# A change to a kernel

A Trainium2 kernel in raw Bass. Each change is traced through the code before it is run; then its result is given, and at the end why.

## The inputs

From the reference program:

~~~python
kernel_name = 'mk_perceiver_d2_seqx_r2_9d626f'
~~~

The reference program's inputs, by name, type and shape:

~~~text
x: float32 [8, 64, 512]
ctx_1024: float32 [8, 1601, 512]
mask_BxS2_bk0: bool [8, 1601]
L0_xattn_wq: float32 [512, 512]
L0_xattn_bq: float32 [512]
L0_xattn_wk: float32 [512, 512]
L0_xattn_bk: float32 [512]
L0_xattn_wv: float32 [512, 512]
L0_xattn_bv: float32 [512]
L0_xattn_wo: float32 [512, 512]
L0_xattn_bo: float32 [512]
L0_attn_Wq: float32 [16, 32, 32]
L0_attn_Wp: float32 [512, 512]
L0_attn_bp: float32 [512]
L0_ffn_gate_w: float32 [64, 512]
L0_ffn_gate_bias: float32 [64]
L0_ffn_Wg: float32 [64, 352, 512]
L0_ffn_Wu: float32 [64, 352, 512]
L0_ffn_Wd: float32 [64, 512, 352]
L0_ffn_Sg: float32 [704, 512]
L0_ffn_Su: float32 [704, 512]
L0_ffn_Sd: float32 [512, 704]
L1_xattn_Wq: float32 [512, 512]
L1_xattn_bq: float32 [512]
L1_xattn_Wkv: float32 [512, 1024]
L1_xattn_bkv: float32 [1024]
L1_xattn_Wo: float32 [512, 512]
L1_xattn_bo: float32 [512]
L1_attn_Wq: float32 [512, 512]
L1_attn_Wk: float32 [512, 512]
L1_attn_Wv: float32 [512, 512]
L1_attn_Wo: float32 [512, 512]
L1_attn_bo: float32 [512]
L1_ffn_rhs: float32 [512, 512]
~~~

## The kernel

This version passes the check below. Parts that the changes do not touch are left out, as marked.

~~~python
from contextlib import ExitStack
import numpy as np
import concourse.bass as bass
from concourse import mybir
F32 = mybir.dt.float32
F32R = mybir.dt.float32r
BF16 = mybir.dt.bfloat16
I32 = mybir.dt.int32
U32 = mybir.dt.uint32
U8 = mybir.dt.uint8
ALU = mybir.AluOpType
ACT = mybir.ActivationFunctionType
AX = mybir.AxisListType
RMAX = bass.bass_isa.ReduceOp.max
P = 128
B, S1, D, S2 = 8, 64, 512, 1601
T = B * S1
NT = T // P
NC = D // P
H, HD = 16, 32
NP = H // 2
E, I, TOPK, NG, TG = 64, 352, 8, 8, 4
NE = E + 2
MAXT = (T * TOPK + E * (P - 1)) // P
NBUF = 4
NCOL = -(-MAXT // NBUF) * NBUF
IJ = [(0, 128), (128, 128), (256, 96)]
KC = [(0, 384), (384, 384), (768, 384), (1152, 449)]
KW = [384, 384, 384, 512]
KN = [384, 384, 384, 450]
KT_N = 13
WGU3_AT = 11384
EPS = 1e-5
NEG = -1e30
ROUND = 12582912.0
# ... lines 36 to 42 stand in the diff
            return ctx.enter_context(nc.sbuf_tensor(name, shape, dt))
        def sem(name):
            return ctx.enter_context(nc.semaphore(name))
        x = sb("x", [P, NT, D])
        xnT = sb("xnT", [P, NC, T])
        zT = xnT[:, :, :].rearrange("p (jj h) t -> p jj h t", jj=2)
        qbd = sb("qbd", [P, NC, B, P])
        z = sb("z", [P, 2, NP, HD])
        ident = sb("ident", [P, P])
        causal = sb("causal", [P, S1])
        halfmask = sb("halfmask", [P, 2])
        bias_c = sb("bias_c", [P, 4, NC])
        bias_r = sb("bias_r", [P, D])
        vbias = sb("vbias", [P, D])
        gbias = sb("gbias", [P, E])
        wbd = sb("wbd", [P, NC, P])
        wsmall = sb("wsmall", [P, NC, HD])
        gatew = sb("gatew", [P, NC, E])
        st = sb("st", [P, NT, 6])
        mv = sb("mv", [P, NT, 2])
        rstd = sb("rstd", [P, NT])
        neg_half = sb("neg_half", [P, NT])
        smx = sb("smx", [P, 2, 16])
        ssum = sb("ssum", [P, 16])
# ... lines 67 to 69 left out
        R0 = sb("R0", [P, 13400])
        S_N = 14200 + NT * D + 4 * NC * D
        with nc.sbuf_tensor("S", [P, S_N], F32) as S:
# ... lines 73 to 75 left out
        slot_at = lambda i: 14200 + NT * D + i * NC * D
        square = lambda v, at, n: v[:, at:at + n * D].rearrange("p (t d) -> p t d", d=D)
# ... lines 78 to 80 left out
        class Arena:
            def __init__(self, region, at=0):
                self.region, self.at = region, at
            def view(self, *dims):
                n = int(np.prod(dims))
                v = self.region[:, self.at:self.at + n]
                self.at += n
                if len(dims) == 1:
                    return v
                names = "abcd"[:len(dims)]
                return v.rearrange(f"p ({' '.join(names)}) -> p {' '.join(names)}",
                                   **{k: d for k, d in zip(names, dims)})
        m = Arena(R1)
        kT = m.view(NC, T)
        v64 = m.view(NT, D)
        s64 = [m.view(NP, 2, S1) for _ in range(2)]
        pT64 = m.view(NP, P)
        ctx0 = m.view(NC, T)
        flat = lambda v: v.rearrange("p a b -> p (a b)")
        m = Arena(R0)
        wgu = [m.view(NC, 2, I) for _ in range(2)]
        wgu.append(Arena(qbd[:, :, :, :].rearrange("p a b c -> p (a b c)")).view(NC, 2, I))
        wgu.append(Arena(R1, WGU3_AT).view(NC, 2, I))
        wdn = [m.view(3, D) for _ in range(3)]
        idle = Arena(flat(xnT[:, :, :]))
        wdn.append(idle.view(3, D))
        xgT = [m.view(NC, P), idle.view(NC, P)]
        xg = [xn[:, k, :] for k in range(NBUF)]
        yrow = [x[:, k, :] for k in range(NBUF)]
# ... lines 110 to 115 left out
        assert m.at <= 13400, m.at
        m = Arena(R1)
# ... lines 118 to 120 left out
        zero512 = m.view(D)
# ... lines 122 to 139 left out
        wnorm = m.view(NT)
        wk = m.view(NT * 8)
        slk = m.view(NT * 8)
        sdiv = m.view(NT * 8)
        smod = m.view(NT * 8)
        tokv = m.view(NT * 8)
        cnt = m.view(E)
        ntile = m.view(E)
        cum = m.view(E)
        base = m.view(E)
        cmp64 = m.view(E)
        oneA = [m.view(8, P) for _ in range(2)]
        eqB = m.view(8, NCOL)
        twoB = [m.view(8, 2, NCOL) for _ in range(2)]
        assert m.at <= 14200, m.at
        iotap = sb("iotap", [P, 1])
        pad_row = sb("pad_row", [P, 1])
        tok_id = sb("tok_id", [P, NT])
        idx_tab = sb("idx_tab", [P, NCOL], I32)
        w_tab = sb("w_tab", [P, NCOL])
        gcol = sb("gcol", [P, NBUF], I32)
        scol = sb("scol", [P, NBUF], I32)
        eot = sb("eot", [P, 2])
        eot_row = sb("eot_row", [1, P], I32)
# ... lines 164 to 169 stand in the diff
            return [region[:, at + NC * k0:at + NC * (k0 + w)].rearrange("p (c k) -> p c k", c=NC)
                    for (k0, _), w in zip(KC, KW)]
        SP = KT_N * P
        ctx_raw, ctx_lo, ctx_hi = chunks(R1, 0), chunks(S_r, 0), chunks(S_r, NC * SP)
        assert WGU3_AT >= NC * (SP + KC[3][0]) and WGU3_AT + NC * 2 * I <= 14200
        qraw, qzero = (R1[:, 2 * NC * SP + i * P:2 * NC * SP + (i + 1) * P] for i in range(2))
        kh = [[sb(f"kh{i}{half}", [P, KN[3]], F32R) for half in "hl"] for i in range(2)]
        qb = [[sb(f"qb{i}{half}", [P, P], F32R) for half in "hl"] for i in range(2)]
        wkv_hi, wkv_lo = ([square(S_r, slot_at(i), NC) for i in ii] for ii in ((0, 2), (1, 3)))
        m = Arena(R0, 13400 - NC * D)
        wq1 = m.view(NC, D)
        pTx = [S[:, 14200 + i * 4 * P:14200 + (i + 1) * 4 * P].rearrange("p (a b) -> p a b", a=4) for i in range(2)]
        mx4 = sb("mx4", [P, 2, 4])
        nmx = sb("nmx", [P, 2])
        rsx = sb("rsx", [P, 2])
        rix = sb("rix", [P, 2])
        m = Arena(R0)
        rhs = m.view(NC, D)
        rabs = m.view(D)
        rscale = m.view(D)
        lscale = m.view(NT)
        linv = m.view(NT)
        rtmp = m.view(NC, D)
        rq = m.view(NC, D // 2).bitcast(BF16)
        lq = m.view(NC, T // 2).bitcast(BF16)
        ld_x = sem("ld_x"); ld_l0kv = sem("ld_l0kv"); ld_l0v = sem("ld_l0v"); ld_l0q = sem("ld_l0q"); ld_l0o = sem("ld_l0o")
        ld_bias = sem("ld_bias"); ld_small = sem("ld_small"); ld_p = sem("ld_p"); ld_boa = sem("ld_boa")
        ld_gate = sem("ld_gate"); ld_sh = sem("ld_sh"); ld_l1q = sem("ld_l1q"); ld_l1o = sem("ld_l1o")
        ld_l1a = sem("ld_l1a"); ld_l1ao = sem("ld_l1ao"); ld_bo1 = sem("ld_bo1"); ld_boa1 = sem("ld_boa1")
        ld_rhs = sem("ld_rhs"); ld_wkv = sem("ld_wkv"); ld_vb1 = sem("ld_vb1")
        consts = sem("consts"); pool_seq = sem("pool_seq"); dve_seq = sem("dve_seq")
        mv_ready = sem("mv_ready"); rstd_ready = sem("rstd_ready"); xn_ready = sem("xn_ready"); xt_made = sem("xt_made"); xT_ready = sem("xT_ready")
        xb_ready = sem("xb_ready"); q_made = sem("q_made"); q_ready = sem("q_ready")
        k_made = sem("k_made"); k_ready = sem("k_ready"); v_made = sem("v_made"); v_ready = sem("v_ready")
        sc_made = sem("sc_made"); sm_ready = sem("sm_ready"); p_ready = sem("p_ready")
        pt_made = sem("pt_made"); pt_act = sem("pt_act"); pt_dve = sem("pt_dve"); pv_made = sem("pv_made")
        z_ready = sem("z_ready"); zt_made = sem("zt_made"); zt_ready = sem("zt_ready")
        pj_made = sem("pj_made"); x_ready = sem("x_ready")
        wbd_ready = sem("wbd_ready"); zpad_set = sem("zpad_set"); rix_ready = sem("rix_ready"); dve_x = sem("dve_x")
        dve_seq3 = sem("dve_seq3"); dve_seq4 = sem("dve_seq4"); pool_seq4 = sem("pool_seq4")
        ff_x = sem("ff_x"); ff_y = sem("ff_y")
        lg_made = sem("lg_made"); lg_exp = sem("lg_exp"); sel_ready = sem("sel_ready"); rank_made = sem("rank_made")
        ab_ready = sem("ab_ready"); tab_made = sem("tab_made"); eot_ready = sem("eot_ready")
        eot_made = sem("eot_made"); tables = sem("tables"); rows_out = sem("rows_out"); acc_out = sem("acc_out")
        sh_g = sem("sh_g"); sh_u = sem("sh_u"); sh_silu = sem("sh_silu"); sh_h = sem("sh_h")
        sh_t = sem("sh_t"); sh_ht = sem("sh_ht"); sh_d = sem("sh_d"); sh_y = sem("sh_y")
# ... lines 216 to 222 stand in the diff
        w_hi = sem("w_hi"); w_lo = sem("w_lo"); hi_ready = sem("hi_ready"); lo_ready = sem("lo_ready"); lo0_ready = sem("lo0_ready")
        pads_set = sem("pads_set"); kx_made = sem("kx_made"); kh_ready = sem("kh_ready"); kl_ready = sem("kl_ready"); vx_made = sem("vx_made"); vx_ready = sem("vx_ready")
        q_taken = sem("q_taken"); qh_set = sem("qh_set"); ql_ready = sem("ql_ready"); sx_made = sem("sx_made"); sx_read = sem("sx_read"); sx_max = sem("sx_max")
        px_ready = sem("px_ready"); ptx_made = sem("ptx_made"); ptx_act = sem("ptx_act"); ptx_dve = sem("ptx_dve")
        pvx_part = sem("pvx_part"); zx_ready = sem("zx_ready")
        ztx_made = sem("ztx_made"); ztx_ready = sem("ztx_ready"); xx_ready = sem("xx_ready")
        rq_ready = sem("rq_ready"); lq_made = sem("lq_made"); lq_ready = sem("lq_ready")
        ff_made = sem("ff_made"); rabs_ready = sem("rabs_ready"); rmax_ready = sem("rmax_ready"); out_done = sem("out_done")
        pj1_made = sem("pj1_made")
        class Chain:
            def __init__(self, eng, s):
                self.eng, self.s, self.n = eng, s, 0
            def __call__(self, ins):
                ins.then_inc(self.s, 1)
                self.n += 1
                self.eng.wait_ge(self.s, self.n)
        def count(eng, value):
            return value if isinstance(value, int) else eng.snap(eng.to_reg(value))
        def ln_dve(dve, link, n):
            for t in range(NT):
                last = nc.vector.bn_stats(st[:, t, :], x[:, t, :])
            link(last)
            for t in range(NT):
                last = nc.vector.bn_aggr(mv[:, t, :], st[:, t, :])
            link(last)
            nc.vector.tensor_scalar(rstd[:, :], mv[:, :, 1], EPS, None, ALU.add).then_inc(mv_ready, 1)
# ... lines 249 to 273 left out
        def q_dve(dve, L, bias, bank=4):
            for dc in range(NC):
                dve.wait_ge(q_made, NC * L + dc + 1)
                src = PS[:, bank + dc, :].rearrange("p (b q) -> p b q", b=B)
                for h in range(2):
                    dst = qbd[:, dc, :, h * S1:(h + 1) * S1]
                    if bias is None:
                        last = nc.vector.tensor_scalar(dst, src, halfmask[:, h:h + 1], None, ALU.mult)
                    else:
                        last = nc.vector.tensor_scalar(dst, src, bias_c[:, bias, dc:dc + 1], halfmask[:, h:h + 1],
                                                       ALU.add, ALU.mult)
                last.then_inc(q_ready, 1)
        def att_pe(pe, L, wo):
# ... lines 287 to 301 left out
            for t in range(NT):
# ... lines 303 to 313 left out
                for m in range(NP):
                    for par in range(2):
                        v0 = (2 * (m % 4) + m // 4) * 64
                        last = nc.tensor.matmul(PS[:, 6 + par, m * 64:(m + 1) * 64],
                                                pT64[64 * par:64 * par + 64, m, :],
                                                v64[64 * par:64 * par + 64, t, v0:v0 + 64],
# ... lines 320 to 356 left out
        def att_dve(dve, link, L, masked, between=()):
            def pre(t):
# ... lines 359 to 361 left out
                if masked:
                    link(nc.vector.tensor_tensor(s, src, causal[:, :].unsqueeze(1).unsqueeze(1)
                                                 .to_broadcast([P, NP, 2, S1]), ALU.add))
# ... lines 365 to 370 left out
            for t in range(NT):
# ... lines 372 to 375 left out
                link(nc.vector.tensor_reduce(ssum[:, :].rearrange("p (a b) -> p a b", a=NP), s64[t % 2],
                                             AX.X, ALU.add))
# ... lines 378 to 393 left out
                nc.vector.tensor_tensor(x[:, t, :], x[:, t, :], PS[:, 5, :], ALU.add).then_inc(x_ready, 1)
            dve.wait_ge(x_ready, (L + 1) * NT)
        XB = [1, 2, 4]
        def add_out_bias(pool, n, after):
            pool.wait_ge(xn_ready, NT * after)
            nc.gpsimd.tensor_tensor(x[:, :, :], x[:, :, :],
                                    bias_r[:, :].unsqueeze(1).to_broadcast([P, NT, D]), ALU.add).then_inc(xb_ready, 1)
        with nc.Block() as block:
            @block.sync
            def _(sp):
# ... lines 404 to 408 left out
                sp.dma_start(vbias[:, :], a["l0_bv"].to_broadcast([P, D])).then_inc(ld_bias, 16)
                sp.dma_start(slot[0][:, :, :], a["l0_wq"]).then_inc(ld_l0q, 16)
                sp.dma_start(bias_r[:, :], a["l0_bo"].to_broadcast([P, D])).then_inc(ld_bias, 16)
                sp.dma_start(slot[3][:, :, :], a["l0_wo"]).then_inc(ld_l0o, 16)
                sp.dma_start(wsmall[:, :, :], a["l0a_wq"]).then_inc(ld_small, 16)
                sp.dma_start(gatew[:, :, :], a["gate_w"]).then_inc(ld_gate, 16)
                sp.dma_start(gbias[:, :], a["gate_b"].to_broadcast([P, E])).then_inc(ld_gate, 16)
                for k in range(2):
                    sp.dma_start(wgu[k], a["w_gu"][E + k]).then_inc(ld_sh, 16)
                    sp.dma_start(wdn[k][:, 0:2, :], a["w_dna"][E + k]).then_inc(ld_sh, 16)
                    sp.dma_start(wdn[k][0:96, 2, :], a["w_dnb"][E + k]).then_inc(ld_sh, 16)
                sp.wait_ge(k_made, NC)
                sp.dma_start(slot[1][:, :, :], a["l0a_wp"]).then_inc(ld_p, 16)
                sp.wait_ge(xb_ready, 1)
                sp.dma_start(bias_r[:, :], a["l0a_bp"].to_broadcast([P, D])).then_inc(ld_boa, 16)
                sp.wait_ge(v_ready, NT)
                sp.dma_start(vbias[:, :], a["l1_bv"].to_broadcast([P, D])).then_inc(ld_vb1, 16)
                sp.dma_start(mask8[:, :], a["mask"][0:1, :].to_broadcast([P, S2])).then_inc(mask_ld, 16)
                for i in range(2):
                    sp.wait_ge(pj_made, NT * (2 - i))
                    sp.dma_start(slot[1 + 2 * i][:, :, :], a["l1_wkv"][:, :, i * D:(i + 1) * D]).then_inc(ld_wkv, 16)
                sp.wait_ge(consts, 1)
                sp.wait_ge(xn_ready, 3 * NT)
# ... lines 432 to 440 stand in the diff
                link(nc.gpsimd.memset(neg_half[:, :], -0.5))
                link(nc.gpsimd.memset(ident[:, :], 0.0))
                link(nc.gpsimd.affine_select(out=ident[:, :], in_=ident[:, :], compare_op=ALU.not_equal, fill=1.0,
                                             base=0, pattern=[[-1, P]], channel_multiplier=1))
                link(nc.gpsimd.memset(causal[:, :], 0.0))
                for h in range(2):
                    r = slice(64 * h, 64 * h + 64)
                    link(nc.gpsimd.affine_select(out=causal[r, :], in_=causal[r, :], compare_op=ALU.is_ge, fill=NEG,
                                                 base=0, pattern=[[-1, S1]], channel_multiplier=1))
                for g in range(4):
                    r = slice(32 * g, 32 * g + 32)
                    link(nc.gpsimd.memset(halfmask[r, 0:1], 1.0 - g % 2))
                    link(nc.gpsimd.memset(halfmask[r, 1:2], float(g % 2)))
                link(nc.gpsimd.memset(wbd[:, :, :], 0.0))
                link(nc.gpsimd.iota(iotap[:, :], [[0, 1]], base=0, channel_multiplier=1,
                                    allow_small_or_imprecise_dtypes=True))
                link(nc.gpsimd.iota(pad_row[:, :], [[0, 1]], base=T, channel_multiplier=1,
                                    allow_small_or_imprecise_dtypes=True))
                link(nc.gpsimd.iota(tok_id[:, :], [[P, NT]], base=-T, channel_multiplier=1,
                                    allow_small_or_imprecise_dtypes=True))
                nc.gpsimd.memset(eot[:, :], 0.0).then_inc(consts, 1)
                ln_pool(pool, 0)
                pool.wait_ge(ld_small, 16)
# ... lines 464 to 480 left out
                nc.gpsimd.memset(zero512, 0.0).then_inc(zpad_set, 1)
            @block.tensor
            def _(pe):
# ... lines 484 to 537 left out
                def shared_out(k):
# ... lines 539 to 542 left out
                    for j, (i0, n) in enumerate(IJ):
# ... lines 544 to 548 left out
                    for j, (i0, n) in enumerate(IJ):
# ... lines 550 to 624 left out
            def _(dve):
# ... lines 626 to 629 left out
                for t in range(NT):
                    dve.wait_ge(v_made, t + 1)
                    nc.vector.tensor_tensor(v64[:, t, :], PS[:, 4 + t, :], vbias[:, :], ALU.add).then_inc(v_ready, 1)
# ... lines 633 to 655 left out
                def shared_add(t):
                    dve.wait_ge(sh_d, 2 * t + 2)
                    nc.vector.tensor_tensor(x[:, t, :], x[:, t, :], PS[:, 7, :], ALU.add).then_inc(sh_y, 1)
# ... lines 659 to 662 left out
                link(nc.vector.tensor_scalar(fl(scores), fl(scores), 1.0, None, ALU.add))
                link(nc.vector.reciprocal(fl(scores), fl(scores)))
                link(nc.vector.tensor_tensor(choice, scores, gbias[:, :].unsqueeze(1).to_broadcast([P, NT, E]), ALU.add))
# ... lines 666 to 669 left out
                link(nc.vector.tensor_tensor(gsum, srt[:, :, :, 0], srt[:, :, :, 1], ALU.add))
# ... lines 671 to 696 left out
                nc.vector.tensor_reduce(sel, eq.rearrange("p a k e -> p a e k"), AX.X, ALU.add).then_inc(sel_ready, 1)
# ... lines 698 to 702 left out
                link(nc.vector.tensor_reduce(wsum, tmp64, AX.X, ALU.add))
                link(nc.vector.tensor_scalar(wsum, wsum, 1e-20, None, ALU.add))
# ... lines 705 to 708 left out
                link(nc.vector.tensor_reduce(wk, eqtf, AX.X, ALU.add))
# ... lines 710 to 712 left out
                for j in range(1, T // P):
                    link(nc.vector.scalar_tensor_tensor(out=ntile, in0=cnt, scalar=float(j * P), in1=ntile,
                                                        op0=ALU.is_gt, op1=ALU.add))
                link(nc.vector.memset(base, 0.0))
                link(nc.vector.tensor_tensor_scan(cum, ntile, base, 0.0, ALU.add, ALU.add))
                link(nc.vector.tensor_tensor(base, cum, ntile, ALU.subtract))
                link(nc.vector.tensor_scalar(base, base, float(P), None, ALU.mult))
                link(nc.vector.tensor_tensor(slotm, PS[:, 0, 0:NT * E].rearrange("p (a b) -> p a b", a=NT),
                                             base.unsqueeze(1).to_broadcast([P, NT, E]), ALU.add))
                link(nc.vector.tensor_scalar(cmp64, cum, iotap[:, 0:1], None, ALU.is_le))
                link(nc.vector.tensor_reduce(eot[:, 0:1], cmp64, AX.X, ALU.add))
# ... lines 724 to 728 left out
                link(nc.vector.tensor_reduce(slk, eqtf, AX.X, ALU.add))
                link(nc.vector.tensor_scalar(sdiv, slk, 1.0 / P, -63.5 / P, ALU.mult, ALU.add))
                link(nc.vector.tensor_scalar(sdiv, sdiv, ROUND, None, ALU.add))
                link(nc.vector.tensor_scalar(sdiv, sdiv, -ROUND, None, ALU.add))
                link(nc.vector.scalar_tensor_tensor(out=smod, in0=sdiv, scalar=-float(P), in1=slk,
                                                    op0=ALU.mult, op1=ALU.add))
# ... lines 735 to 747 left out
                                            smod[:, k8].unsqueeze(2).to_broadcast([P, 8, P]), ALU.is_equal)
                    link(nc.vector.tensor_tensor(eqB, iota128[:, 0:NCOL].unsqueeze(1).to_broadcast([P, 8, NCOL]),
                                                 sdiv[:, k8].unsqueeze(2).to_broadcast([P, 8, NCOL]), ALU.is_equal))
                    nc.vector.tensor_tensor(twoB[t % 2][:, :, 0, :], eqB,
                                            tokv[:, k8].unsqueeze(2).to_broadcast([P, 8, NCOL]), ALU.mult)
                    nc.vector.tensor_tensor(twoB[t % 2][:, :, 1, :], eqB,
                                            wk[:, k8].unsqueeze(2).to_broadcast([P, 8, NCOL]),
                                            ALU.mult).then_inc(ab_ready, 1)
                dve.wait_ge(eot_made, 1)
                nc.vector.tensor_copy(eot_row[:, :], PS[0:1, 0, 0:P])
                link(nc.vector.tensor_scalar(wsum[:, 0:1], cum[:, E - 1:E], 1.0 / NBUF, 0.5 - 0.5 / NBUF,
                                             ALU.mult, ALU.add))
                link(nc.vector.tensor_scalar(wsum[:, 0:1], wsum[:, 0:1], ROUND, None, ALU.add))
                link(nc.vector.tensor_scalar(wsum[:, 0:1], wsum[:, 0:1], -ROUND - 2.0, None, ALU.add))
                nc.vector.tensor_copy(n_iter[:, :], wsum[0:1, 0:1])
                dve.wait_ge(tab_made, NT)
                nc.vector.tensor_scalar(idx_tab[:, :], PS[:, 1, 0:NCOL], pad_row[:, 0:1], None, ALU.add)
                nc.vector.tensor_copy(w_tab[:, :], PS[:, 1, NCOL:2 * NCOL]).then_inc(tables, 1)
                shared_add(3)
                dve.wait_ge(tables, 1)
                dve.wait_ge(sh_y, NT)
        def iterations(eng):
            return eng.value_load(n_iter[0:1, 0:1], min_val=T * TOPK // P // NBUF - 2, max_val=NCOL // NBUF - 2) + 2
        def tile_before(r, k):
# ... lines 772 to 784 stand in the diff
        SLOTS = [[[words(slot) for slot in step] for step in half] for half in SLOTS]
        PRE = [words(text) for text in PRE]
        PRE_MADE = [w for part in PRE for w in part if w[0] != "s"]
        MADE = [[w for step in half for slot in step for w in slot if w[0] != "s"] for half in SLOTS]
        AT = [sum(len(q) for q in MADE[:dc]) for dc in range(4)]
        GROUPS = [(dc, w) for dc in range(4) for w in MADE[dc]]
        assert len(GROUPS) % 2 == 0 and PRE_MADE[-2:] == MADE[3][-2:] and len(PRE_MADE) == len(MADE[3])
        KTS = [[kt for kt in range(KT_N) if kt // 4 == tg] for tg in range(4)]
        rows = lambda kt: min(P, S2 - kt * P)
        plan = lambda b, dc: PRE_MADE if isinstance(b, int) and b < 0 else MADE[dc]
        group_of = lambda b, dc, w: AT[dc] + plan(b, dc).index(w)
        bank_of = lambda b, dc, w: 6 + group_of(b, dc, w) % 2
        chunk_of = lambda w: w[1] if w[0] == "k" else min(w[1] // 3, 3)
        key_half = lambda b, dc: 4 * b + dc + 1
        value_unit = lambda b, dc: 2 * b + (2 if dc == 3 else 1)
        def xattn_sync(sp):
            def load_ctx(b, bv):
                for c, (k0, n) in enumerate(KC):
                    sp.wait_ge(kx_made, 4 * (4 * b - 1) + c + 1)
                    sp.dma_start(ctx_raw[c][:, :, 0:n],
                                 a["ctxT"][bv, :, :, k0:k0 + n].rearrange("e p c k -> (e p) c k")
                                 ).then_inc(ctx_ld[c], 16)
            sp.wait_ge(mask_set, 1)
            sp.dma_start(mask8[:, :], a["mask"][1:2, :].to_broadcast([P, S2])).then_inc(mask_ld, 16)
            load_ctx(1, slice(1, 2))
            with sp.Fori(2, B) as b:
                sp.wait_ge(ld_l1q, 16)
                sp.wait_ge(mask_set, b)
                sp.dma_start(mask8[:, :], a["mask"][bass.ds(b, 1), :].to_broadcast([P, S2])).then_inc(mask_ld, 16)
                load_ctx(b, bass.ds(b, 1))
# ... lines 815 to 822 left out
            sp.dma_start(bias_r[:, :], a["l1a_bo"].to_broadcast([P, D])).then_inc(ld_boa1, 16)
# ... lines 824 to 830 left out
        def xattn_pool(pool):
# ... lines 832 to 836 left out
            def take_q(b, dc, bv):
                hi, lo = qb[dc % 2]
                nc.gpsimd.tensor_copy(qraw[:, :].unsqueeze(1) if not isinstance(bv, int) else qraw[:, :],
                                      qbd[:, dc, bv, :]).then_inc(q_taken, 1)
                pool.wait_ge(q_taken, 4 * b + dc + 1)
                nc.gpsimd.tensor_tensor(hi[:, :], qraw[:, :], qzero[:, :], ALU.add).then_inc(qh_set, 1)
# ... lines 843 to 855 left out
            with pool.Fori(1, B) as b:
                pool.wait_ge(q_ready, 3 * NC)
                pool.wait_ge(sx_made, 32 * b - 8)
                take_q(b, 0, bass.ds(b, 1))
                for c in range(4):
                    ctx_rest(b, c)
                for dc in (1, 2, 3):
                    pool.wait_ge(sx_made, 32 * b + 8 * (dc - 1))
                    take_q(b, dc, bass.ds(b, 1))
        def xattn_pe(pe):
            def group(b, dc, w):
                kind, i = w
                at, bank, made = group_of(b, dc, w), bank_of(b, dc, w), plan(b, dc)
# ... lines 869 to 876 left out
                if not (made is PRE_MADE and made.index(w) < 2):
                    dc2, (kind2, i2) = (dc, made[made.index(w) - 2]) if made is PRE_MADE else GROUPS[at - 2]
                    b2 = b if at >= 2 else b - 1
# ... lines 880 to 883 left out
                if kind == "k":
# ... lines 885 to 893 left out
                else:
                    f0, k0 = (0 if dc == 3 else 256), i * P - KC[need][0]
                    for cc in range(NC):
                        for w3, x3 in ((wkv_hi, ctx_hi), (wkv_hi, ctx_lo), (wkv_lo, ctx_hi)):
                            last = nc.tensor.matmul(PS[:, bank, 0:256], x3[need][:, cc, k0:k0 + P],
# ... lines 899 to 902 left out
            def score(b, dc, c):
# ... lines 904 to 907 left out
                if not (isinstance(b, int) and b < 0 and c == 0):
                    pe.wait_ge(sx_read, 8 * h + 2 * c)
                (qh, ql), (kh_, kl_) = qb[(dc + 1) % 2], kh[c % 2]
                for q3, k3 in ((qh, kh_), (qh, kl_), (ql, kh_)):
                    for p in range(2):
                        r = 64 * p
                        last = nc.tensor.matmul(PS[:, p, 0:n], q3[r:r + 64, :], k3[r:r + 64, 0:n],
                                                start=(q3 is qh and k3 is kh_), stop=(q3 is ql))
# ... lines 916 to 922 left out
            def turn_p(b, dc, p, tg):
                if tg == 0:
                    pe.wait_ge(px_ready, 2 * (4 * b + dc) + p + 1)
                for i, kt in enumerate(KTS[tg]):
# ... lines 927 to 930 left out
            def pv(b, dc, p, tg):
# ... lines 932 to 937 left out
                for i, kt in enumerate(KTS[tg]):
# ... lines 939 to 1006 left out
        def xattn_act(act):
# ... lines 1008 to 1021 left out
            def half(b, dc, bv, more=True):
                h = 4 * b + dc
                fetch = dc == 2 and not isinstance(b, int)
# ... lines 1025 to 1059 left out
            with act.Fori(0, B - 1) as b:
                for dc in range(4):
                    half(b, dc, bass.ds(S1 * b, S1))
            for dc in range(3):
                half(B - 1, dc, slice(T - S1, T))
            half(B - 1, 3, slice(T - S1, T), more=False)
        def xattn_dve(dve):
            link = Chain(dve, dve_seq3)
            seq = dve_x
            def v_out(b, dc, i):
                n, hf = rows(i), 0 if dc == 3 else 1
                dve.wait_ge(vx_made, KT_N * value_unit(b, dc) + i + 1)
                nc.vector.tensor_tensor(vx[hf][0:n, i, :], PS[0:n, bank_of(b, dc, ("v", i)), 0:256],
                                        vbias[0:n, hf * 256:hf * 256 + 256], ALU.add).then_inc(vx_ready, 1)
            def key_low(b, dc, c):
# ... lines 1075 to 1077 left out
                nc.vector.scalar_tensor_tensor(out=lo[:, 0:n], in0=PS[:, bank_of(b, dc, ("k", c)), 0:n],
                                               scalar=bias_c[:, 3, f:f + 1], in1=hi[:, 0:n].bitcast(F32),
                                               op0=ALU.add, op1=ALU.subtract).then_inc(kl_ready, 1)
            def masked(b, dc, c):
                h, (k0, n) = key_half(b, dc), KC[c]
                for p in range(2):
# ... lines 1084 to 1086 left out
                    nc.vector.tensor_tensor_reduce(out=sx[2 * ((dc + 1) % 2) + p][:, k0:k0 + n], in0=PS[:, p, 0:n],
                                                   in1=maskadd[:, k0:k0 + n], scale=1.0, scalar=-3e38, op0=ALU.add,
# ... lines 1089 to 1102 left out
            def project_out(t):
                dve.wait_ge(xb_ready, 3)
                dve.wait_ge(pj1_made, t + 1)
                nc.vector.tensor_tensor(x[:, t, :], x[:, t, :], PS[:, 6 + t % 2, :], ALU.add).then_inc(xx_ready, 1)
# ... lines 1107 to 1121 left out
                        nc.vector.tensor_copy(pTx[1][0:n, :, :].rearrange("p a b -> p (a b)")[:, 0:w],
                                              PS[0:n, 3, 0:w]).then_inc(ptx_dve, 1)
                        for w in share[1 + tg // 2]:
                            token(b, dc, w)
                        if not more and tg == 1:
                            project_out(p)
                        if not more and tg == 3 and p == 1:
                            project_out(2)
                    dve.wait_ge(rix_ready, n2 + 1)
                    dve.wait_ge(pvx_part, 4 * n2 + 4)
                    for q in range(2):
                        r = slice(64 * q, 64 * q + 64)
                        ins = nc.vector.tensor_scalar(z[r, hf, j, :], PS[r, 4, q * HD:(q + 1) * HD],
                                                      rix[r, p:p + 1], None, ALU.mult)
                    ins.then_inc(zx_ready, 1)
                    for w in share[3]:
                        token(b, dc, w)
            nc.vector.memset(rix[:, :], 0.0).then_inc(zx_ready, 1)
            for c in (2, 3):
                n = KC[c][1]
                dve.wait_ge(hi_ready, c + 1)
                nc.vector.tensor_tensor(ctx_lo[c][:, :, 0:n], ctx_raw[c][:, :, 0:n],
                                        ctx_hi[c][:, :, 0:n].bitcast(F32), ALU.subtract).then_inc(lo0_ready, 1)
            set_mask(1)
# ... lines 1146 to 1152 stand in the diff
            for w in PRE[1]:
                token(-1, 3, w)
            with dve.Fori(0, B - 1) as b:
                for dc in range(4):
                    half(b, dc)
            for dc in range(3):
                half(B - 1, dc)
            half(B - 1, 3, more=False)
            project_out(NT - 1)
            dve.wait_ge(xx_ready, NT)
        with nc.Block() as block:
            @block.sync
            def _(sp):
                def load(r, k):
                    i = NBUF * r + k
                    e = sp.value_load(eot_row[0:1, column(r, k)], min_val=0, max_val=E - 1)
                    ev = bass.ds(e, 1)
                    if not isinstance(r, int):
                        sp.wait_ge(u_made, i - NBUF + 1)
                    sp.dma_start(wgu[k].rearrange("p c g i -> p (c g i)"),
                                 a["w_gu2"][ev, :, :].rearrange("e p n -> (e p) n")).then_inc(w_gu[k], 16)
                    if not isinstance(r, int):
                        sp.wait_ge(y_made, i - NBUF + 1)
                    sp.dma_start(wdn[k][:, 0:2, :].rearrange("p c n -> p (c n)"),
                                 a["w_dna2"][ev, :, :].rearrange("e p n -> (e p) n")).then_inc(w_dn[k], 16)
                    sp.dma_start(wdn[k][0:96, 2, :],
                                 a["w_dnb"][ev, :, :].rearrange("e p n -> (e p) n")).then_inc(w_dn[k], 16)
                n = iterations(sp)
# ... lines 1181 to 1187 stand in the diff
                for c, (k0, w) in enumerate(KC):
                    sp.dma_start(ctx_raw[c][:, :, 0:w], a["ctxT"][0, :, :, k0:k0 + w]).then_inc(ctx_ld[c], 16)
# ... lines 1190 to 1197 stand in the diff
                def gather(r, k):
                    i = NBUF * r + k
                    pool.wait_ge(tables, 1)
                    if not (isinstance(r, int) and r == 0):
                        pool.wait_ge(xg_made, i - NBUF + 1)
                    nc.gpsimd.tensor_copy(gcol[:, k:k + 1], idx_tab[:, column(r, k)]).then_inc(gcol_set, 1)
                    col_set = count(pool, i + 1)
                    pool.wait_ge(tables, 1)
                    pool.wait_ge(gcol_set, col_set)
                    pool.indirect_dma_start(out=xg[k], out_offset=None, in_=xrow,
                                            in_offset=bass.IndirectOffsetOnAxis(ap=gcol[:, k:k + 1], axis=0)
# ... lines 1209 to 1224 stand in the diff
                for i in range(2):
                    rest(wkv_lo[i], slot[1 + 2 * i], wkv_hi[i], w_lo, w_hi, i + 1)
                for k in range(NBUF):
                    gather(1, k)
                    scatter(0, k)
                with pool.Fori(2, n) as r:
                    for k in range(NBUF):
                        gather(r, k)
                        scatter(r - 1, k)
                for k in range(NBUF):
                    scatter(n - 1, k)
                    if k in (1, 2):
                        ctx_rest(0, k - 1)
                pool.wait_ge(hi_ready, 4)
                xattn_pool(pool)
            @block.tensor
            def _(pe):
                def after_first(r, k):
                    return not (isinstance(r, int) and r == 0 and k == 0)
                def rows_t(r, k):
                    pe.wait_ge(xg_loaded[k], 16 * (r + 1))
                    if after_first(r, k):
                        pe.wait_ge(xg_ready, NBUF * r + k)
# ... lines 1248 to 1250 left out
                def gate_up(r, k, gu):
                    i = NBUF * r + k
                    if gu == 0:
                        pe.wait_ge(xg_ready, i + 1)
# ... lines 1255 to 1261 left out
                def hidden_t(r, k):
# ... lines 1263 to 1266 left out
                    for j, (i0, w) in enumerate(IJ):
                        last = nc.tensor.transpose(PS[0:w, 2, j * P:(j + 1) * P], hid[:, i0:i0 + w], ident[:, :])
                    last.then_inc(ht_made, 1)
                def down(r, k):
# ... lines 1271 to 1273 left out
                    if after_first(r, k):
                        pe.wait_ge(y_ready, i)
                    for j, (i0, w) in enumerate(IJ):
                        last = nc.tensor.matmul(PS[:, 3, :], hT[0:w, j, :], wdn[k][0:w, j, :],
                                                start=(j == 0), stop=(j == 2))
                    last.then_inc(y_made, 1)
# ... lines 1280 to 1289 left out
                n = iterations(pe)
                pe.wait_ge(tables, 1)
                rows_t(0, 0)
                for k in range(NBUF):
                    step(0, k)
                with pe.Fori(1, n - 1) as r:
                    for k in range(NBUF):
                        step(r, k)
                for k in range(NBUF):
                    step(n - 1, k, more=k < NBUF - 1)
                hidden_t(n - 1, NBUF - 1)
                down(n - 1, NBUF - 1)
                xattn_pe(pe)
            @block.scalar
            def _(act):
                def rows_copy(r, k):
                    act.wait_ge(xg_made, NBUF * r + k + 1)
                    nc.scalar.copy(xgT[k % 2].rearrange("p a b -> p (a b)"), PS[:, 4, :]).then_inc(xg_ready, 1)
                def silu(r, k):
                    i = NBUF * r + k
                    act.wait_ge(g_made, i + 1)
                    if not (isinstance(i, int) and i == 0):
                        act.wait_ge(h_ready, i)
                    nc.scalar.activation(act_g, PS[:, 0, 0:I], ACT.Silu).then_inc(silu_ready, 1)
# ... lines 1314 to 1323 stand in the diff
                    if more:
                        rows_copy(*tile_after(r, k))
                    if not (isinstance(r, int) and r == 0 and k == 0):
                        rows_out_copy(*tile_before(r, k))
                n = iterations(act)
                act.wait_ge(ld_wkv, 32)
                for i in range(2):
                    nc.scalar.copy(wkv_hi[i], slot[1 + 2 * i][:, :, :]).then_inc(w_hi, 1)
                act.wait_ge(tables, 1)
                rows_copy(0, 0)
                for r in range(2):
                    for k in range(NBUF):
                        step(r, k)
                with act.Fori(2, n - 1) as r:
                    for k in range(NBUF):
                        step(r, k)
                for k in range(NBUF):
                    step(n - 1, k, more=k < NBUF - 1)
                    if k in (1, 2):
                        ctx_high(0, k - 1)
                rows_out_copy(n - 1, NBUF - 1)
                act.wait_ge(u_made, NBUF * n)
                xattn_act(act)
            @block.vector
            def _(dve):
                def mul(r, k):
# ... lines 1350 to 1352 left out
                    if not (isinstance(i, int) and i == 0):
                        dve.wait_ge(ht_made, i)
                    nc.vector.tensor_tensor(hid, act_g, PS[:, 1, 0:I], ALU.mult).then_inc(h_ready, 1)
                def hidden_copy(r, k):
                    i = NBUF * r + k
                    dve.wait_ge(ht_made, i + 1)
                    if not (isinstance(i, int) and i == 0):
                        dve.wait_ge(y_made, i)
# ... lines 1361 to 1374 left out
        with nc.Block() as block:
# ... lines 1376 to 1438 left out
            def _(dve):
# ... lines 1440 to 1450 left out
                def rhs_rounded():
                    link(nc.vector.tensor_tensor(rtmp, rhs, rabs.unsqueeze(1).to_broadcast([P, NC, D]), ALU.mult))
                    link(nc.vector.tensor_scalar(rtmp, rtmp, ROUND, None, ALU.add))
                def rhs_integers():
                    nc.vector.tensor_scalar(rq, rtmp, -ROUND, None, ALU.add).then_inc(rq_ready, 1)
# ... lines 1456 to 1461 left out
                for t in range(NT):
                    last = nc.vector.tensor_scalar(xn[:, t, :], xn[:, t, :], linv[:, t:t + 1], ROUND,
                                                   ALU.mult, ALU.add)
                link(last)
                for t in range(NT):
                    nc.vector.tensor_scalar(xn[:, t, :], xn[:, t, :], -ROUND, None, ALU.add).then_inc(lq_made, 1)
                for t in range(NT):
# ... lines 1469 to 1472 left out
                    nc.vector.tensor_tensor(x[:, t, :], x[:, t, :], rtmp[:, t, :], ALU.add).then_inc(ff_x, 1)
# ... lines 1474 to 1479 left out
def kernel(**inputs):
# ... lines 1481 to 1484 left out
    col = lambda b: b.reshape(NC, P).T
    row = lambda b: b.reshape(1, -1)
    ctxT = g["ctx_1024"].transpose(0, 2, 1)
    gate = _np.concatenate([g["L0_ffn_Wg"], g["L0_ffn_Sg"].reshape(2, I, D)])
    up = _np.concatenate([g["L0_ffn_Wu"], g["L0_ffn_Su"].reshape(2, I, D)])
    down = _np.concatenate([g["L0_ffn_Wd"], g["L0_ffn_Sd"].reshape(D, 2, I).transpose(1, 0, 2)]).transpose(0, 2, 1)
    gu = _np.stack([gate, up], axis=1).reshape(NE, 2, I, NC, P).transpose(0, 4, 3, 1, 2)
    laid = {
        "x": g["x"].reshape(NT, P, D).transpose(1, 0, 2),
        "ctx0": ctxT[:, :, :S1].reshape(B, NC, P, S1).transpose(2, 1, 0, 3).reshape(P, NC, T),
# ... lines 1495 to 1499 left out
        "bias_c": _np.stack([col(g["L0_xattn_bq"]), col(g["L0_xattn_bk"]), col(g["L1_xattn_bq"]),
                             col(g["L1_xattn_bkv"][:D])], axis=1),
        "l0a_wq": g["L0_attn_Wq"].reshape(NC, 4, HD, HD).transpose(1, 3, 0, 2).reshape(P, NC, HD),
        "l0a_wp": _heads64(g["L0_attn_Wp"].T), "l0a_bp": row(g["L0_attn_bp"]),
        "gate_w": _lin(g["L0_ffn_gate_w"].T), "gate_b": row(g["L0_ffn_gate_bias"]),
        "w_gu2": gu.reshape(NE, P, NC * 2 * I),
        "w_dna2": down[:, :2 * P].reshape(NE, 2, P, D).transpose(0, 2, 1, 3).reshape(NE, P, 2 * D),
        "w_dnb": down[:, 2 * P:],
        "l1_wq": _lin(g["L1_xattn_Wq"]), "l1_wkv": _lin(g["L1_xattn_Wkv"]), "l1_bv": row(g["L1_xattn_bkv"][D:]),
        "l1_wo": _heads(g["L1_xattn_Wo"]), "l1_bo": row(g["L1_xattn_bo"]),
        "l1a_wq": _lin(g["L1_attn_Wq"].T), "l1a_wk": _lin(g["L1_attn_Wk"].T), "l1a_wv": _lin(g["L1_attn_Wv"].T),
        "l1a_wo": _heads64(g["L1_attn_Wo"].T), "l1a_bo": row(g["L1_attn_bo"]),
# ... lines 1512 to 1515 left out
    for name, v in laid.items():
        v = _np.ascontiguousarray(v)
        arrays[f"in_{name}"] = v
        args[name] = nc.dram_tensor(f"in_{name}", v.shape, mybir.dt.from_np(v.dtype), kind="ExternalInput").ap()
    args["w_gu"] = args["w_gu2"].rearrange("e p (c g i) -> e p c g i", c=NC, g=2)
    args["w_dna"] = args["w_dna2"].rearrange("e p (c n) -> e p c n", c=2)
    y = nc.dram_tensor("out_0", (T, D), F32, kind="ExternalOutput").ap()
    perceiver(nc, args, y)
    r = _run(nc, [arrays], core_ids=[0])
    return r.results[0]["out_0"].reshape(B, S1, D)
~~~

## The check

Each version is built for the chip and then run in the instruction-level simulator with its race detector on. The run must end, and the outputs must be finite and agree with the reference within bounds. A version can fail by a data race, a semaphore race, a deadlock, NaN or inf, wrong values, a read of memory that it has not written, or a refusal by the build. The simulator fills memory that was never written with NaN and refuses most reads of bytes that still belong to an earlier tile.

## Change 1, to the kernel above

~~~diff
--- before.py
+++ after.py
@@ -36,7 +36,7 @@
 SC = float(HD) ** -0.5
 ROUTED_SCALE = 2.5
 def perceiver(nc, a, out):
-    acc = nc.dram_tensor("moe_acc", (T + P, D), F32, kind="Internal").ap()
+    acc = [nc.dram_tensor(f"moe_acc{i}", (T + P, D), F32, kind="Internal").ap() for i in range(2)]
     xrow = nc.dram_tensor("moe_rows", (T + P, D), F32, kind="Internal").ap()
     with ExitStack() as ctx:
         def sb(name, shape, dt=F32):
@@ -164,6 +164,7 @@
         n_iter = sb("n_iter", [1, 1], I32)
         m = Arena(R0)
         vx = [m.view(KT_N, D // 2) for _ in range(2)]
+        x_odd = Arena(R0, m.at).view(NT, D)
         sx = [m.view(S2) for _ in range(4)]
         assert m.at <= 13400, m.at
         def chunks(region, at):
@@ -216,7 +217,7 @@
         w_gu = [sem(f"w_gu{k}") for k in range(NBUF)]; w_dn = [sem(f"w_dn{k}") for k in range(NBUF)]; g_made = sem("g_made"); u_made = sem("u_made")
         silu_ready = sem("silu_ready"); h_ready = sem("h_ready"); ht_made = sem("ht_made")
         ht_ready = sem("ht_ready"); xg_loaded = [sem(f"xg_loaded{k}") for k in range(NBUF)]; xg_made = sem("xg_made")
-        xg_ready = sem("xg_ready"); y_made = sem("y_made"); y_ready = sem("y_ready"); y_added = sem("y_added")
+        xg_ready = sem("xg_ready"); y_made = sem("y_made"); y_ready = sem("y_ready"); y_added = [sem(f"y_added{i}") for i in range(2)]
         gcol_set = sem("gcol_set"); scol_set = sem("scol_set"); acc_in = sem("acc_in")
         ctx_ld = [sem(f"ctx_ld{c}") for c in range(4)]
         mask_ld = sem("mask_ld"); mask_set = sem("mask_set")
@@ -432,9 +433,11 @@
                 sp.wait_ge(zpad_set, 1)
                 sp.dma_start(xrow[0:T, :].rearrange("(t p) d -> p t d", p=P), xn[:, :, :]).then_inc(rows_out, 16)
                 sp.dma_start(xrow[T:T + P, :], zero512).then_inc(rows_out, 16)
-                sp.dma_start(acc[T:T + P, :], zero512).then_inc(acc_out, 16)
+                sp.dma_start(acc[0][T:T + P, :], zero512).then_inc(acc_out, 16)
+                for t in range(NT + 1):
+                    sp.dma_start(acc[1][t * P:(t + 1) * P, :], zero512).then_inc(acc_out, 16)
                 sp.wait_ge(rows_out, 32)
-                sp.wait_ge(acc_out, 16)
+                sp.wait_ge(acc_out, 16 * (NT + 2))
             @block.gpsimd
             def _(pool):
                 link = Chain(pool, pool_seq)
@@ -772,13 +775,15 @@
             return (r, k - 1) if k else (r - 1, NBUF - 1)
         def tile_after(r, k):
             return (r, k + 1) if k < NBUF - 1 else (r + 1, 0)
+        def scatters_before(r, k):
+            return NBUF // 2 * r + k // 2
         def column(r, k):
             return slice(NBUF * r + k, NBUF * r + k + 1) if isinstance(r, int) else bass.ds(NBUF * r + k, 1)
         SLOTS = [
             (("k0 v0", "v1 s0 k1", "v2", "s1 k2"), ("v3", "v4 s2 k3", "v5", "s3 v6")),
             (("k0 v7", "v8 s0 k1", "v9", "s1 k2"), ("v10", "v11 s2 k3", "", "s3 v12")),
             (("k0 k1", "s0 k2", "s1 k3", ""), ("", "s2", "", "s3")),
-            (("k0 v0 v1", "v2 s0 v3", "k1 v4", "s1 v5 v6"), ("k2 v7", "v8 s2 v9", "k3 v10", "v11 s3 v12")),
+            (("v0 v1 k0", "v2 s0 v3", "k1 v4", "s1 v5 v6"), ("k2 v7", "v8 s2 v9", "k3 v10", "v11 s3 v12")),
         ]
         PRE = ["k0 v0 v1 v2 k1 v3 v4 v5 v6 v7 v8", "s0 k2 v9 s1 k3 v10 s2 v11 s3 v12"]
         words = lambda text: [(w[0], int(w[1:])) for w in text.split()]
@@ -1146,7 +1151,10 @@
             dve.wait_ge(ld_vb1, 16)
             for w in PRE[0]:
                 token(-1, 3, w)
-            dve.wait_ge(acc_in, 16)
+            dve.wait_ge(acc_in, 32)
+            for t in range(NT):
+                last = nc.vector.tensor_tensor(x[:, t, :], x[:, t, :], x_odd[:, t, :], ALU.add)
+            link(last)
             ln_dve(dve, link, 3)
             xt_copy(dve, nc.vector.tensor_copy, 3, (1, 3))
             q_dve(dve, 2, 2, bank=0)
@@ -1181,7 +1189,7 @@
                 for k in range(NBUF):
                     load(0, k)
                     if k == 0:
-                        sp.dma_start(acc[0:T, :].rearrange("(t p) d -> p t d", p=P), x[:, :, :]).then_inc(acc_out, 16)
+                        sp.dma_start(acc[0][0:T, :].rearrange("(t p) d -> p t d", p=P), x[:, :, :]).then_inc(acc_out, 16)
                 with sp.Fori(1, n) as r:
                     for k in range(NBUF):
                         load(r, k)
@@ -1190,8 +1198,9 @@
                 sp.wait_ge(y_made, NBUF * n)
                 sp.dma_start(wq1, a["l1_wq"]).then_inc(ld_l1q, 16)
                 sp.dma_start(bias_r[:, :], a["l1_bo"].to_broadcast([P, D])).then_inc(ld_bo1, 16)
-                sp.wait_ge(y_added, 16 * NBUF * n)
-                sp.dma_start(x[:, :, :], acc[0:T, :].rearrange("(t p) d -> p t d", p=P)).then_inc(acc_in, 16)
+                for i, dst in enumerate((x[:, :, :], x_odd)):
+                    sp.wait_ge(y_added[i], 16 * (NBUF // 2) * n)
+                    sp.dma_start(dst, acc[i][0:T, :].rearrange("(t p) d -> p t d", p=P)).then_inc(acc_in, 16)
                 xattn_sync(sp)
             @block.gpsimd
             def _(pool):
@@ -1209,16 +1218,17 @@
                                             ).then_inc(xg_loaded[k], 16)
                 def scatter(r, k):
                     i = NBUF * r + k
-                    pool.wait_ge(acc_out, 32)
+                    pool.wait_ge(acc_out, 16 * (NT + 3))
                     pool.wait_ge(y_ready, i + 1)
-                    if not (isinstance(i, int) and i == 0):
-                        pool.wait_ge(y_added, 16 * i)
+                    if not (isinstance(r, int) and r == 0 and k < 2):
+                        pool.wait_ge(y_added[k % 2], 16 * scatters_before(r, k))
                     nc.gpsimd.tensor_copy(scol[:, k:k + 1], idx_tab[:, column(r, k)]).then_inc(scol_set, 1)
                     col_set = count(pool, i + 1)
                     pool.wait_ge(tables, 1)
                     pool.wait_ge(scol_set, col_set)
-                    pool.indirect_dma_start(out=acc, out_offset=bass.IndirectOffsetOnAxis(ap=scol[:, k:k + 1], axis=0),
-                                            in_=yrow[k], in_offset=None, compute_op=ALU.add).then_inc(y_added, 16)
+                    pool.indirect_dma_start(out=acc[k % 2],
+                                            out_offset=bass.IndirectOffsetOnAxis(ap=scol[:, k:k + 1], axis=0),
+                                            in_=yrow[k], in_offset=None, compute_op=ALU.add).then_inc(y_added[k % 2], 16)
                 n = iterations(pool)
                 for k in range(NBUF):
                     gather(0, k)
@@ -1314,10 +1324,10 @@
                 def rows_out_copy(r, k):
                     i = NBUF * r + k
                     if isinstance(i, int) and i == 0:
-                        act.wait_ge(acc_out, 32)
+                        act.wait_ge(acc_out, 16 * (NT + 3))
                     act.wait_ge(y_made, i + 1)
                     if not (isinstance(r, int) and r == 0):
-                        act.wait_ge(y_added, 16 * (i - NBUF + 1))
+                        act.wait_ge(y_added[k % 2], 16 * (scatters_before(r - 1, k) + 1))
                     nc.scalar.activation(yrow[k], PS[:, 3, :], ACT.Copy, scale=w_tab[:, column(r, k)]).then_inc(y_ready, 1)
                 def step(r, k, more=True):
                     silu(r, k)
~~~

### Trace

1. Hunks in order.
 - `acc` becomes two DRAM tensors `moe_acc0` and `moe_acc1`.
 - `x_odd` is a new view in R0 after `vx`.
 - `y_added` becomes two semaphores.
 - Block 1, sync: pad rows of `acc[0]` and all five blocks of `acc[1]` are zeroed; the `acc_out` wait rises.
 - `scatters_before` is new, and the first slot of half 3 becomes `v0 v1 k0`.
 - `xattn_dve` waits `acc_in` 32, adds `x_odd` into `x`, then links.
 - Sync block 2 writes `acc[0]` from `x`, and two DMAs read the two sums back.
 - `scatter` on Pool and `rows_out_copy` on ACT use the parity semaphores.

2. `acc_out` totals. NT = 512/128 = 4. Block 1 issues one DMA for `acc[0][T:T+P, :]` and `for t in range(NT + 1)`, five DMAs, so 6 × 16 = 96, and the wait is 16 × (NT + 2) = 96. The five blocks cover rows 0 to 639, all T + P rows of `acc[1]`. Block 2 adds one more, total 112 = 16 × (NT + 3), which both Pool and ACT await. Each wait equals the full issued total, so no partial DMA count can meet it. Nothing of `acc[1]` is added to before it is zeroed.

3. `x_odd` space. `vx` takes 2 × 13 × 256 = 6656 words, so `x_odd` is R0[6656:8704]. `Arena(R0, m.at)` does not advance `m`, so `sx` still ends at 6656 + 4 × 1601 = 13060, below 13400. `wq1` starts at 13400 − 2048 = 11352, clear of `x_odd`. The two `wgu` tiles take 5632 words, and `wdn[0]` and `wdn[1]` are 5632:7168 and 7168:8704. Does the `x_odd` load overwrite weights in use? `sp.wait_ge(y_made, NBUF * n)` precedes it, and `down` was the last reader. Closed.

4. `x_odd` against `sx[0]` (6656:8257) and `sx[1]` (8257:9858). `masked` writes those for half −1, where (3+1)%2 = 0. `PRE[0]` holds only k and v words; every s word is in `PRE[1]`, which DVE runs after the adds and `link(last)`. The v words of `PRE[0]` write `vx[0]`, words 0:3328. The overlap is ordered.

5. The DVE add. All operands are F32 SBUF views [128, 512], legal for VectorE. `acc_in` receives two DMAs, total 32, and the wait is 32. The four adds are followed by a completion wait on the last before `ln_dve` reads `x`; the Trainium skill's PSUM page calls the VectorE queue strict FIFO. Closed for this reader.

6. Parity counts in `scatter`. `scatters_before(r, k)` = 2r + k//2. At (0,0) and (0,1) there is no wait. At (0,2) it is 1, so `y_added[0]` ≥ 16. At (0,3), `y_added[1]` ≥ 16. At (5,2) it is 11, so 176, exactly the even scatters already issued. At (n−1,3) it is 2n−1. Each accumulator has one accumulate DMA in flight at most, which meets the DMA page's rule about accumulates on the same bytes. `scol[:, k:k+1]` is rewritten only after scatter (r−1,k), of the same parity, completed.

7. ACT's reuse of `yrow[k]`. `rows_out_copy(r, k)` waits `scatters_before(r - 1, k) + 1` scatters. For (1,0) this is 1, scatter (0,0). For (1,3) it is 2, scatters (0,1) and (0,3). For (n−1,3) it is 2(n−2)+2 = 2n−2, which includes (n−2,3). Correct for reuse inside the loop.

8. Slot order. MADE[3] still has 17 words and ends in v11, v12; the lengths 11, 10, 4, 17 total 42, so the assert holds and bank parity is unchanged. Could v0 read ctx chunk 0 before it is ready, if the readiness wait hangs on k0? Lines 869-876 that hold this wait are left out. The printed order already puts v3, `chunk_of` 1, before k1, so a wait tied to k words alone would not have served that order either. The deciding lines are absent and the verdict does not rest on this.

9. The read-back in sync. The loop is:
 `for i, dst in enumerate((x[:, :, :], x_odd)):` with `sp.wait_ge(y_added[i], 16 * (NBUF // 2) * n)` and then the DMA into `dst`. Trip i = 0 waits only `y_added[0]` ≥ 32n, then writes all of `x[:, :, :]`. Trip i = 1 waits `y_added[1]` ≥ 32n, then writes `x_odd`. The totals 2n per parity are right. The question is who still uses `x` when trip 0 issues.

10. `yrow = [x[:, k, :] for k in range(NBUF)]`, so `yrow[1]` and `yrow[3]` are x[:, 1, :] and x[:, 3, :], the sources of the odd scatters. The last events are: ACT `rows_out_copy(n-1, 2)` with `y_ready` 4n−1; Pool scatter (n−1,2) into `acc[0]`, raising `y_added[0]` to 32n; ACT `rows_out_copy(n - 1, NBUF - 1)`, which writes `yrow[3]` and brings `y_ready` to 4n; Pool scatter (n−1,3), which reads `yrow[3]` and raises `y_added[1]` to 32n.

11. Does another wait on sync cover it? `y_made` ≥ 4n marks the final PE `down`, which comes before the ACT copy into `yrow[3]`, not after. The intervening `wq1` and `bias_r` DMAs carry no wait from ACT or Pool. `y_added[0]` = 32n implies only that `y_ready` reached 4n−1. Thus the write of x[:, 3, :] by the `acc[0]` read-back is unordered both with ACT's write of the last `yrow[3]` and with scatter (n−1,3)'s DMA read. The former single wait at 16 × NBUF × n covered every scatter; the split lost that for trip 0. DMA queue order gives nothing between the read-back on sync and scatter (n−1,3) on Pool: the DMA page says that nothing orders DMAs across the 16 engines except completion semaphores.

12. Weighing. Space, totals, in-loop reuse and DVE ordering hold. The slot reorder stays partly unseen. The missing edge in step 11 exists for every n and on every schedule, and concerns the same SBUF bytes with two writers and a reader. If timing went badly, values would also be wrong, but the race detector should meet the unordered access first. The forecast is a data race on x[:, 3, :] between the first read-back DMA and the trailing odd scatter or ACT copy.

Verdict before the run: it fails with a data race (chance of passing: 4 in 100).

### Result

The version failed with a data race.

~~~text
RaceCondition: Single-core race (core 0)
WRITE(x) without proper synchronization with prior op WRITE(x) which is Activation instruction #271, but this WRITE is only synchronized with Activation instructions through #270. The current op is SDMA packets on HWDGE queue of SP (qSPDynamicHW) engines 0,1,2,3,4,5,6,7,8,9,10,11,12,13,14,15 (#231 on engine 0).
Prior Instruction I-5285 : ACT Activation out=[dt.float32@x_set+1536:[[2048, 128], [1, 512]]] in=[dt.float32@PS_set+1536:[[4096, 128], [1, 512]], 0, dt.float32@w_tab_set:R[Activation_tmp_5283][[96, 128], [1, 1]], 0] func=ActivationFunctionType.Copy  update:S[y_ready]++1
Current Instruction I-1858 :  SP DMACopy wait:S[y_added0]>=R[SP_tmp_1855] out=[dt.float32@x_set:[[2048, 128], [512, 4], [1, 512]]] in=[dt.float32@moe_acc0_set:[[512, 128], [65536, 4], [1, 512]]] queue=qSPDynamicHW mode=Copy oob_is_err=True cce_op=AluOpType.bypass single_packet=False ant_dge_precooked=True  update:S[acc_in]+=16
~~~

## Trying a fix

Step 11 of the trace found this fault. In the message, Activation #271 is the prior `rows_out_copy` write at `x_set+1536`, which is `x[:, 3, :]`; the current SP DMA reads `moe_acc0` into all of `x` and waits only `y_added0`. Both parity totals must precede the write of `x`.

~~~diff
--- before.py
+++ after.py
@@ -1199,6 +1199,7 @@
                 sp.dma_start(wq1, a["l1_wq"]).then_inc(ld_l1q, 16)
                 sp.dma_start(bias_r[:, :], a["l1_bo"].to_broadcast([P, D])).then_inc(ld_bo1, 16)
+                for i in range(2):
+                    sp.wait_ge(y_added[i], 16 * (NBUF // 2) * n)
                 for i, dst in enumerate((x[:, :, :], x_odd)):
-                    sp.wait_ge(y_added[i], 16 * (NBUF // 2) * n)
                     sp.dma_start(dst, acc[i][0:T, :].rearrange("(t p) d -> p t d", p=P)).then_inc(acc_in, 16)
                 xattn_sync(sp)
~~~

After both waits of 32n, every scatter has read its `yrow` and every ACT copy behind `y_ready` has finished, so neither read-back meets a user of `x`. The totals are unchanged and Pool issues all scatters without waiting on `acc_in`, so no deadlock arises. Remaining risk: the first race hid everything later, including the `x_odd` overlap with `sx` and the reorder to `v0 v1 k0`, whose readiness waits stand in left-out lines. That risk looks modest. Chance of passing: 84 in 100.

The patched version passed the check.

The run confirms that both parity totals before either read-back end the reported race, and the check found no second fault; the patched version was not run on a chip. The patch cures the fault. It gives up the overlap of the `acc[0]` read-back with the last odd scatter, while the two accumulators stay. The run did not test the move to `v0 v1 k0` alone.

## Why change 1 failed

The deciding rule comes from the code's wait counts: a write of a whole buffer has to be ordered after the last use of each slice. The Trainium skill's DMA page adds that nothing orders DMAs across the 16 engines, and that the ordering a kernel author has is the completion semaphore. Before the change, the single `y_added` wait at 16 × NBUF × n covered every scatter.

On a chip (not run), a late ACT copy could overwrite the sum read back, or an odd scatter could read overwritten rows, so harm is possible.

The trace in hindsight. The forecast was right. Steps 9 to 11 decided it. Step 8 has one false phrase, "bank parity is unchanged": with AT[3] = 25, `v0` moves from group 26 to 25 (bank 6 to 7) and `v1` from 27 to 26 (bank 7 to 6); only `k0`, 25 to 27, stays in bank 7. Its doubt about ctx readiness rested on left-out lines; the patched version keeps the reorder, so the check accepts it. The same pass settles the `x_odd` space, `acc_out` totals and parity waits for the check. The odd scatter's read of `x`, also named in step 11, is not in the message; the patched version orders that read before the read-back as well.

To carry over. When one completion semaphore is split by parity, list every buffer slice whose last use the old total covered. Each later writer of the whole buffer must be ordered after both parts, for instance by waits on both or by another wait that implies them, even if its own source depends on only one.
